# A change to a kernel

A Trainium2 kernel in Tile for eight cores. Each change is traced through the code before it is run; then its result is given, and at the end why.

## The inputs

From the reference program:

~~~python
kernel_name = 'mk_seq_preln_d1_jaxref_r8_34bab7'
~~~

The reference program's inputs, by name, type and shape, before any split over the cores:

~~~text
L0_attn_x: bfloat16 [2, 2048, 128]
L0_attn_in_W: bfloat16 [128, 128]
L0_attn_in_b: bfloat16 [128]
L0_attn_log_dt: bfloat16 [128]
L0_attn_C: bfloat16 [128, 32, 2]
L0_attn_log_A_real: bfloat16 [128, 32]
L0_attn_A_imag: bfloat16 [128, 32]
L0_attn_D_skip: bfloat16 [128]
L0_attn_glu_W: bfloat16 [256, 128]
L0_attn_glu_b: bfloat16 [256]
L0_attn_out_W: bfloat16 [128, 128]
L0_attn_out_b: bfloat16 [128]
L0_ffn_router_w: bfloat16 [128, 14]
L0_ffn_rms_w: bfloat16 [14, 128]
L0_ffn_w1: bfloat16 [14, 128, 256]
L0_ffn_w2: bfloat16 [14, 256, 128]
L0_ffn_rms_w_s: bfloat16 [2, 128]
L0_ffn_w1_s: bfloat16 [2, 128, 256]
L0_ffn_w2_s: bfloat16 [2, 256, 128]
~~~

## The kernel

This version passes the check below.

~~~python
from contextlib import ExitStack
import numpy as np
import ml_dtypes
from concourse import bass, mybir
F32 = mybir.dt.float32
BF = mybir.dt.bfloat16
ALU = mybir.AluOpType
AF = mybir.ActivationFunctionType
PI = float(np.pi)
MAGIC = 1.5 * 2.0 ** 23
LN_EPS = 1e-5
RMS_EPS = 1.1920929e-07
EPS = 1e-9
def input_shard_spec():
    c = ("core_a", "core_b", "hbm")
    return {
        "L0_attn_log_dt": (c,),
        "L0_attn_C": (c, None, None),
        "L0_attn_log_A_real": (c, None),
        "L0_attn_A_imag": (c, None),
        "L0_attn_D_skip": (c,),
        "L0_attn_x": (("core_a",), ("core_b", "hbm"), None),
    }
def kernel(tc, ins, outs):
    nc = tc.nc
    I = {k[3:]: v for k, v in ins.items()}
    out = outs[0]
    V, A, P, T, SP = nc.vector, nc.scalar, nc.gpsimd, nc.tensor, nc.sync
    A.preload_act_table_set("natural_log_exp_and_others")
    cb = np.zeros((128, 384), np.float32)
    cb[:, 0:128] = np.eye(128)
    cb[:, 128:256] = np.arange(128)[None, :] >= np.arange(128)[:, None]
    cb[:, 256:384] = np.eye(128)[:, np.arange(128).reshape(64, 2).T.reshape(-1)]
    c_bf = nc.inline_tensor(cb.astype(ml_dtypes.bfloat16))
    ET = mybir.EngineType
    with ExitStack() as stack:
        sb = stack.enter_context(tc.sbuf_pool(name="sb", bufs=1))
        ps = stack.enter_context(tc.psum_pool(name="ps", bufs=1))
        stack.enter_context(tc.manual_schedule(engines={ET.PE, ET.Activation, ET.DVE, ET.Pool}))
        def S(shape, dt, name):
            return sb.tile(shape, dt, name=name)
        def PT(shape, dt, name):
            return ps.tile(shape, dt, name=name, tag="t", bufs=2)
        pf_stack = ExitStack()
        pf = pf_stack.enter_context(tc.psum_pool(name="pf", bufs=1))
        def PM(shape, name):
            return pf.tile(shape, F32, name=name, tag="m", bufs=4)
        def tn(name, s=(4,)):
            return S([128] + list(s), F32, name)
        xt = S([128, 4, 128], BF, "xt")
        SP.dma_start(out=xt[:, 0:2, :], in_=I["attn_x"][0, 0:256].rearrange("(p i) d -> p i d", i=2))
        ldt = S([128, 16], BF, "ldt")
        A.dma_start(out=ldt[:], in_=I["attn_log_dt"][:].partition_broadcast(128))
        A.dma_start(out=xt[:, 2:4, :], in_=I["attn_x"][0, 256:512].rearrange("(c p) d -> p c d", c=2))
        lar = S([128, 4], BF, "lar")
        SP.dma_start(out=lar[:], in_=I["attn_log_A_real"][:].rearrange("(g h) n -> (h n) g", h=4))
        aim = S([128, 4], BF, "aim")
        P.dma_start(out=aim[:], in_=I["attn_A_imag"][:].rearrange("(g h) n -> (h n) g", h=4))
        Cc = S([128, 4, 2], BF, "Cc")
        cbf = S([128, 384], BF, "cbf")
        SP.dma_start(out=cbf[:], in_=c_bf[:])
        ident = cbf[:, 0:128]
        evenodd = cbf[:, 256:384]
        cmask = cbf[:, 128:256]
        inw = S([128, 128], BF, "inw")
        A.dma_start(out=inw[:], in_=I["attn_in_W"][:])
        SP.dma_start(out=Cc[:], in_=I["attn_C"][:].rearrange("(g h) n t -> (h n) g t", h=4))
        inb = S([1, 128], BF, "inb")
        SP.dma_start(out=inb[:], in_=I["attn_in_b"][:].unsqueeze(0))
        rmsn = S([16, 128], BF, "rmsn")
        SP.dma_start(out=rmsn[0:14, :], in_=I["ffn_rms_w"][:])
        SP.dma_start(out=rmsn[14:16, :], in_=I["ffn_rms_w_s"][:])
        Dbc = S([128, 16], BF, "Dbc")
        SP.dma_start(out=Dbc[:], in_=I["attn_D_skip"][:].partition_broadcast(128))
        w1 = S([128, 16, 256], BF, "w1")
        w2 = S([128, 16, 256], BF, "w2")
        SP.dma_start(out=w1[:, 14:16, :], in_=I["ffn_w1_s"][:].rearrange("e d f -> d e f"))
        SP.dma_start(out=w1[:, 0:14, :], in_=I["ffn_w1"][:].rearrange("e d f -> d e f"))
        mi = S([128, 81], F32, "mi")
        P.iota(mi[:, 0:65], [[1, 65]], base=0, channel_multiplier=0, allow_small_or_imprecise_dtypes=True)
        P.iota(mi[:, 65:81], [[128, 16]], base=0, channel_multiplier=0, allow_small_or_imprecise_dtypes=True)
        ms = S([128, 129], F32, "ms")
        P.iota(ms[:], [[1, 129]], base=-64, channel_multiplier=0, allow_small_or_imprecise_dtypes=True)
        epsb = S([128, 3], F32, "epsb")
        V.memset(epsb[:, 2:3], RMS_EPS * LN_EPS / (1 + RMS_EPS))
        V.memset(epsb[:, 0:1], LN_EPS)
        V.memset(epsb[:, 1:2], -PI / 2)
        mhalf = S([128, 5], F32, "mhalf")
        V.memset(mhalf[:], -0.5)
        ones = S([1, 512], BF, "ones")
        V.memset(ones[:], 1.0)
        onem = S([128, 128], BF, "onem")
        V.memset(onem[:], 1.0 / 128)
        gpad = S([128, 4, 4, 32], BF, "gpad")
        V.memset(gpad[:], 0.0)
        zcs = S([128, 4, 16], F32, "zcs")
        zsn = S([128, 2, 4, 16], F32, "zsn")
        d0 = S([128, 4, 4, 16], F32, "d0")
        Z = S([128, 257], F32, "Z")
        P.memset(zcs[:], 0.0)
        P.memset(zsn[:], 0.0)
        P.memset(d0[:], 0.0)
        P.memset(Z[:, 0:1], 0.0)
        U = S([128, 8, 64], BF, "U")
        Ysend = S([128, 8, 64], BF, "Ysend")
        Yr = S([128, 8, 64], BF, "Yr")
        fin = [S([128, w_], BF, "fin%d" % k) for k, w_ in enumerate((256, 128, 128))]
        allo = [S([128, 8, 256], BF, "allo0")] + [S([64, 8, 2, 128], BF, "allo%d" % c) for c in (1, 2)]
        cc = stack.enter_context(tc.collective(replica_groups=[list(range(8))], shared_outs=[U[:], Yr[:], allo[0][:], allo[1][:], allo[2][:]], sems=6))
        s1, s2, *s3 = cc.sems
        dt = tn("dt")
        for h in range(4):
            A.activation(dt[32 * h:32 * h + 32, :], ldt[32 * h:32 * h + 32, h::4], AF.Exp)
        ear = tn("ear")
        A.activation(ear[:], lar[:], AF.Exp)
        st1 = S([128, 4, 6], F32, "st1")
        mv1 = S([128, 4, 2], F32, "mv1")
        nal = tn("nal")
        P.tensor_tensor(nal[:], ear[:], dt[:], op=ALU.mult)
        th = tn("th")
        ph = S([128, 4, 81], F32, "ph")
        for i in range(4):
            if i == 2:
                V.scalar_tensor_tensor(th[:], aim[:], 1.0 / (2 * PI), dt[:], op0=ALU.mult, op1=ALU.mult)
                V.tensor_tensor(ph[:], mi[:].unsqueeze(1).to_broadcast([128, 4, 81]), th[:].unsqueeze(2).to_broadcast([128, 4, 81]), op=ALU.mult)
            V.bn_stats(out=st1[:, i, :], in_=xt[:, i, :])
        for i in range(4):
            V.bn_aggr(out=mv1[:, i, :], in_=st1[:, i, :])
        d1, d2, den, rd, pr_, pi_, k1, k2, k3, k4 = (tn(n) for n in ["d1", "d2", "den", "rd", "pr_", "pi_", "k1", "k2", "k3", "k4"])
        P.tensor_tensor(d2[:], aim[:], aim[:], op=ALU.mult)
        P.tensor_tensor(d1[:], ear[:], ear[:], op=ALU.mult)
        P.tensor_tensor(den[:], d1[:], d2[:], op=ALU.add)
        lnv = tn("lnv")
        rs1 = tn("rs1")
        ep = S([128, 4, 129], F32, "ep")
        for g in range(4):
            A.activation(ep[:, g, :], ms[:], AF.Exp, scale=nal[:, g:g + 1])
            if g == 2:
                A.activation(lnv[:], mv1[:, :, 1], AF.Ln, bias=epsb[:, 0:1])
            if g == 3:
                A.activation(rs1[:], lnv[:], AF.Exp, scale=-0.5)
        kk = S([128, 4, 81], F32, "kk")
        f = S([128, 2, 4, 81], F32, "f")
        V.reciprocal(rd[:], den[:])
        V.tensor_scalar(kk[:], ph[:], MAGIC, MAGIC, op0=ALU.add, op1=ALU.subtract)
        inwT = S([128, 128], BF, "inwT")
        wt_ps = PT([128, 128], BF, "wt_ps")
        T.transpose(wt_ps[:], inw[:], ident)
        V.tensor_copy(inwT[:], wt_ps[:])
        V.tensor_tensor(f[:, 0], ph[:], kk[:], op=ALU.subtract)
        xn = S([128, 4, 128], BF, "xn")
        def norm1(i):
            V.tensor_scalar(xn[:, i, :], xt[:, i, :], mv1[:, i, 0:1], rs1[:, i:i + 1], op0=ALU.subtract, op1=ALU.mult)
        for i in range(4):
            norm1(i)
        V.scalar_tensor_tensor(f[:, 1], f[:, 0], -1.0, f[:, 0], op0=ALU.mult, op1=ALU.max)
        sc = S([128, 2, 4, 81], F32, "sc")
        TW = 6.2831845
        A.activation(sc[:, 0], f[:, 0], AF.Sin, scale=TW)
        A.activation(sc[:, 1], f[:, 1], AF.Sin, scale=TW, bias=epsb[:, 1:2])
        sn, nc_ = sc[:, 0], sc[:, 1]
        u_ps = PM([128, 512], "u_ps")
        T.matmul(u_ps[:], lhsT=ones[:, 0:128], rhs=inb[:].unsqueeze(1).to_broadcast([1, 4, 128]), start=True, stop=False, skip_group_check=True)
        xnT_ps = PT([128, 512], BF, "xnT_ps")
        for i in range(4):
            T.transpose(xnT_ps[:, 128 * i:128 * i + 128], xn[:, i, :], ident)
        xnT = S([128, 512], BF, "xnT")
        def order(nat, half):
            v = nat[:, 256 * half:256 * half + 256]
            return v.rearrange("d (p i) -> d i p", i=2) if half == 0 else v.rearrange("d (c q s) -> d c s q", c=2, s=2)
        V.tensor_copy(order(xnT, 0), xnT_ps[:, 0:256].rearrange("d (i p) -> d i p", i=2))
        V.tensor_copy(xnT[:, 256:512], xnT_ps[:, 256:512])
        for c in range(4):
            T.matmul(u_ps[:, c * 128:(c + 1) * 128], lhsT=xnT[:, c * 128:(c + 1) * 128], rhs=inwT[:], start=False, stop=True, skip_group_check=True)
        us = S([128, 8, 64], BF, "us")
        A.copy(us[:].rearrange("p s (h c) -> p c (s h)", c=4), u_ps[:].rearrange("p (c x) -> p c x", c=4))
        P.tensor_tensor(pr_[:], ear[:], rd[:], op=ALU.mult)
        P.tensor_tensor(pi_[:], aim[:], rd[:], op=ALU.mult)
        c2 = tn("c2", (4, 2))
        P.tensor_scalar(c2[:], Cc[:], 2.0, 0.0, op0=ALU.mult, op1=ALU.add)
        P.tensor_tensor(k1[:], c2[:, :, 1], pi_[:], op=ALU.mult)
        P.tensor_tensor(k2[:], c2[:, :, 0], pr_[:], op=ALU.mult)
        P.tensor_tensor(k3[:], c2[:, :, 0], pi_[:], op=ALU.mult)
        P.tensor_tensor(k4[:], c2[:, :, 1], pr_[:], op=ALU.mult)
        KC, MC, Mx = (tn(n, (2, 4)) for n in ["KC", "MC", "Mx"])
        P.tensor_tensor(KC[:, 0, :], k1[:], k2[:], op=ALU.subtract)
        P.tensor_tensor(KC[:, 1, :], k3[:], k4[:], op=ALU.add)
        P.tensor_tensor(MC[:], KC[:], ep[:, :, 63].unsqueeze(1).to_broadcast([128, 2, 4]), op=ALU.mult)
        P.tensor_copy(Mx[:, 0, :], MC[:, 1, :])
        P.tensor_scalar(Mx[:, 1, :], MC[:, 0, :], -1.0, 0.0, op0=ALU.mult, op1=ALU.add)
        r, nr = tn("r"), tn("nr")
        P.tensor_tensor(r[:], ep[:, :, 0], ep[:, :, 0], op=ALU.mult)
        P.tensor_scalar(nr[:], r[:], -1.0, 0.0, op0=ALU.mult, op1=ALU.add)
        P.tensor_copy(d0[:, :, :, 1:16], r[:].unsqueeze(1).unsqueeze(3).to_broadcast([128, 4, 4, 15]))
        Er = S([128, 4, 129], BF, "Fr")
        Ei = S([128, 4, 129], BF, "Fi")
        P.tensor_tensor(Ei[:, :, 0:64], ep[:, :, 0:64], sn[:, :, 64:0:-1], op=ALU.mult)
        rcs = S([128, 4, 16], F32, "rcs")
        rsn = S([128, 2, 4, 16], F32, "rsn")
        rb = r[:].unsqueeze(2).to_broadcast([128, 4, 16])
        nrb = nr[:].unsqueeze(2).to_broadcast([128, 4, 16])
        P.tensor_tensor(rcs[:], nc_[:, :, 65:81], nrb, op=ALU.mult)
        P.tensor_tensor(rsn[:, 0], sn[:, :, 65:81], rb, op=ALU.mult)
        w1_, w2_, w3_ = (tn(n, (2, 4)) for n in ["w1_", "w2_", "w3_"])
        Cv = tn("Cv", (3, 4))
        V.tensor_tensor(w1_[:], MC[:], nc_[:, :, 1].unsqueeze(1).to_broadcast([128, 2, 4]), op=ALU.mult)
        V.tensor_tensor(w2_[:], Mx[:], sn[:, :, 1].unsqueeze(1).to_broadcast([128, 2, 4]), op=ALU.mult)
        V.scalar_tensor_tensor(Er[:, :, 0:64], ep[:, :, 0:64], -1.0, nc_[:, :, 64:0:-1], op0=ALU.mult, op1=ALU.mult)
        V.tensor_tensor(w3_[:], w2_[:], w1_[:], op=ALU.subtract)
        V.scalar_tensor_tensor(Ei[:, :, 64:129], ep[:, :, 64:129], -1.0, sn[:, :, 0:65], op0=ALU.mult, op1=ALU.mult)
        V.tensor_tensor(Cv[:, 0:2, :], w3_[:], KC[:], op=ALU.subtract)
        V.tensor_tensor(Cv[:, 2, :], KC[:, 0, :], w3_[:, 0, :], op=ALU.subtract)
        V.scalar_tensor_tensor(Er[:, :, 64:129], ep[:, :, 64:129], -1.0, nc_[:, :, 0:65], op0=ALU.mult, op1=ALU.mult)
        Gr, Gi, t1, t2, t3 = ([S([128, 128], d_, n + str(g)) for g in range(4)] for n, d_ in (("Gr", BF), ("Gi", BF), ("t1", F32), ("t2", F32), ("t3", F32)))
        def t2_(g):
            P.tensor_scalar(t2[g][:], Ei[:, g, 128:0:-1], Cv[:, 2, g:g + 1], 0.0, op0=ALU.mult, op1=ALU.add)
        inc = cc.remote_dma_broadcast_einops(U[:], us[:], remote_sem=s1, rearrange="R P S F -> S P R F")
        cc.wait_inc(s1, inc, acquire=[U[:]])
        for g in range(4):
            t2_(g)
        P.tensor_tensor(rsn[:, 1], sn[:, :, 65:81], nrb, op=ALU.mult)
        P.tensor_copy(w2[0:1, 0, 0:1], us[0:1, 0, 0:1])
        P.tensor_copy(w2[0:1, 14, 0:1], us[0:1, 0, 0:1])
        gluw = S([128, 2, 128], BF, "gluw")
        SP.dma_start(out=gluw[:], in_=I["attn_glu_W"][:].rearrange("(t p) d -> p t d", t=2))
        outw = S([128, 128], BF, "outw")
        SP.dma_start(out=outw[:], in_=I["attn_out_W"][:])
        glub = S([128, 3], BF, "glub")
        SP.dma_start(out=glub[:, 0:2], in_=I["attn_glu_b"][:].rearrange("(k p) -> p k", k=2))
        SP.dma_start(out=glub[:, 2:3], in_=I["attn_out_b"][:].unsqueeze(1))
        rtw = S([128, 14], BF, "rtw")
        SP.dma_start(out=rtw[:], in_=I["ffn_router_w"][:])
        outb = S([1, 128], BF, "outb")
        SP.dma_start(out=outb[:], in_=I["attn_out_b"][:].unsqueeze(0))
        SP.dma_start(out=w2[:, 14:16, :], in_=I["ffn_w2_s"][:].rearrange("e (p k) d -> p e (k d)", k=2))
        SP.dma_start(out=w2[:, 0:14, :], in_=I["ffn_w2"][:].rearrange("e (p k) d -> p e (k d)", k=2))
        FT_ps = [PT([128, 4, 128], BF, "FT_ps%d" % k) for k in range(2)]
        FT = [S([128, 4, 128], BF, "FT%d" % k) for k in range(2)]
        for k, E_ in ((1, Ei), (0, Er)):
            for g in range(4):
                T.transpose(FT_ps[k][:, g, :], E_[:, g, 0:128], ident)
        for g in range(4):
            A.activation(t1[g][:], Ei[:, g, 128:0:-1], AF.Copy, scale=Cv[:, 1, g:g + 1])
            if g == 1:
                A.copy(FT[1][:], FT_ps[1][:])
                A.copy(FT[0][:], FT_ps[0][:])
        P.tensor_scalar(t3[3][:], Er[:, 3, 128:0:-1], Cv[:, 0, 3:4], 0.0, op0=ALU.mult, op1=ALU.add)
        P.tensor_tensor(Gr[3][:], t1[3][:], t3[3][:], op=ALU.add)
        for w_, g in ("r0", "i0", "r1", "i1", "i2", "i3", "r2"):
            g = int(g)
            if w_ == "r":
                V.scalar_tensor_tensor(Gr[g][:], Er[:, g, 128:0:-1], Cv[:, 0, g:g + 1], t1[g][:], op0=ALU.mult, op1=ALU.add)
            else:
                V.scalar_tensor_tensor(Gi[g][:], Er[:, g, 128:0:-1], Cv[:, 1, g:g + 1], t2[g][:], op0=ALU.mult, op1=ALU.add)
        A.mul(zcs[:, :, 1:16], nc_[:, :, 66:81], -1.0)
        A.copy(zsn[:, 1, :, 1:16], sn[:, :, 66:81])
        A.mul(zsn[:, 0, :, 1:16], sn[:, :, 66:81], -1.0)
        def Uc(ch):
            return U[:].rearrange("p r (h c) -> p r h c", c=4)[:, :, ch, :]
        S_ps = PT([128, 2, 2, 4, 16], F32, "S_ps")
        for ri in (1, 0):
            for g in range(4):
                for h in range(4):
                    T.matmul(S_ps[32 * h:32 * h + 32, ri, :, g, :], lhsT=FT[ri][:, g, 32 * h:32 * h + 32], rhs=Uc(4 * g + h),
                             start=(ri == 1 and g == 0), stop=True, skip_group_check=True, tile_position=(0, 32 * h))
        DU = S([128, 8, 16, 4], BF, "DU")
        P.tensor_tensor(DU[:], U[:].rearrange("p r (h c) -> p r h c", c=4), Dbc[:].unsqueeze(1).unsqueeze(3).to_broadcast([128, 8, 16, 4]), op=ALU.mult)
        wp = PT([128, 3, 128], BF, "wp")
        for k in range(2):
            T.transpose(wp[:, k, :], gluw[:, k, :], ident)
        T.transpose(wp[:, 2, :], outw[:], ident)
        gluwT = S([128, 2, 128], BF, "gluwT")
        A.copy(gluwT[:], wp[:, 0:2, :])
        outwT = S([128, 128], BF, "outwT")
        A.copy(outwT[:], wp[:, 2, :])
        xa, xc = tn("xa"), tn("xc")
        P.tensor_scalar(xa[:], rs1[:], 1.0, 1.0, op0=ALU.mult, op1=ALU.add)
        P.tensor_tensor(xc[:], mv1[:, :, 0], rs1[:], op=ALU.mult)
        K0 = [S([128, 4, 128], BF, "K0%d" % h) for h in range(4)]
        kps = [PM([128, 4, 128], "kp%d" % h) for h in range(4)]
        for g in range(4):
            for t_, (F_, G_) in enumerate(((Er, Gr), (Ei, Gi))):
                for h in range(4):
                    pr = slice(32 * h, 32 * h + 32)
                    T.matmul(kps[h][:, g, :], lhsT=F_[pr, g, 0:128], rhs=G_[g][pr, :], start=(t_ == 0 and g == 0), stop=(t_ == 1),
                             skip_group_check=True, tile_position=(32 * h, 0))
        def mask_pool(h):
            A.copy(K0[h][:], kps[h][:])
            P.affine_select(K0[h][:], K0[h][:], [[0, 4], [1, 128]], ALU.is_ge, 0.0, base=0, channel_multiplier=-1)
        mask_pool(0)
        mask_pool(1)
        mask_pool(2)
        A.copy(K0[3][:], kps[3][:])
        xp = [ps.tile([128, 2, 128], F32, name="x1_%d" % k, tag="x%d" % k, bufs=1) for k in range(2)]
        def preload(s_, first=False):
            for k in range(2):
                T.matmul(xp[k][:].rearrange("p i d -> p (i d)"), lhsT=(ident, evenodd)[k], rhs=s_[:, 2 * k:2 * k + 2, :].rearrange("p i d -> p (i d)"), start=first, stop=False, skip_group_check=True)
        def preload_t(s_, first=False):
            for i in range(4):
                T.matmul(xT[i // 2][:, 128 * (i % 2):128 * (i % 2) + 128], lhsT=s_[:, i, :], rhs=(ident, evenodd)[i // 2], start=first and i % 2 == 0, stop=False, skip_group_check=True)
        for k in range(2):
            T.matmul(xp[k][:], lhsT=ones[:, 0:128], rhs=outb[:].unsqueeze(1).to_broadcast([1, 2, 128]), start=True, stop=False, skip_group_check=True)
        rp = PT([128, 16], BF, "rp")
        T.transpose(rp[:], rmsn[:], ident[0:16, 0:16])
        rms = S([128, 16], F32, "rms")
        A.copy(rms[:], rp[:])
        rm_ps = PT([128, 14], F32, "rm_ps")
        T.matmul(rm_ps[:], lhsT=onem[:], rhs=rtw[:], start=True, stop=True)
        Sv = S_ps[:].rearrange("p a b g c -> p a b (g c)")
        q1 = S([128, 2, 2, 64], F32, "q1")
        q2 = S([128, 2, 2, 64], F32, "q2")
        V.tensor_tensor(q1[:].rearrange("p a b x -> p (a b) x"), S_ps[:].rearrange("p a b g c -> p (a b) (g c)"),
                        rcs[:].rearrange("p g c -> p (g c)").unsqueeze(1).to_broadcast([128, 4, 64]), op=ALU.mult)
        V.tensor_tensor(q2[:], Sv[:, ::-1], rsn[:].rearrange("p a g c -> p a (g c)").unsqueeze(2).to_broadcast([128, 2, 2, 64]), op=ALU.mult)
        q3 = S([128, 256], F32, "q3")
        V.tensor_tensor(q3[:], q1[:].rearrange("p a b x -> p (a b x)"), q2[:].rearrange("p a b x -> p (a b x)"), op=ALU.add)
        V.tensor_tensor_scan(Z[:, 1:257], d0[:].rearrange("p k g c -> p (k g c)"), q3[:], 0.0, op0=ALU.mult, op1=ALU.add)
        Zv = Z[:, 0:256].rearrange("p (a b x) -> p a b x", a=2, b=2)
        z1 = S([128, 2, 2, 64], F32, "z1")
        z2 = S([128, 2, 2, 64], F32, "z2")
        V.tensor_tensor(z1[:].rearrange("p a b x -> p (a b) x"), Zv.rearrange("p a b x -> p (a b) x"),
                        zcs[:].rearrange("p g c -> p (g c)").unsqueeze(1).to_broadcast([128, 4, 64]), op=ALU.mult)
        V.tensor_tensor(z2[:], Zv[:, ::-1], zsn[:].rearrange("p a g c -> p a (g c)").unsqueeze(2).to_broadcast([128, 2, 2, 64]), op=ALU.mult)
        H = S([128, 2, 2, 4, 16], BF, "H")
        V.tensor_tensor(H[:].rearrange("p a b g c -> p (a b g c)"), z1[:].rearrange("p a b x -> p (a b x)"), z2[:].rearrange("p a b x -> p (a b x)"), op=ALU.add)
        V.tensor_tensor(K0[3][:], K0[3][:], cmask.unsqueeze(1).to_broadcast([128, 4, 128]), op=ALU.mult)
        rtwc = S([128, 14], F32, "rtwc")
        V.tensor_tensor(rtwc[:], rtw[:], rm_ps[:], op=ALU.subtract)
        y_ps = [PM([128, 128], "y_ps%d" % h) for h in range(4)]
        def yo(h, g):
            return y_ps[h][:].rearrange("p (t g) -> p g t", g=4)[:, g, :]
        for h in range(4):
            T.matmul(y_ps[h][:].rearrange("p (r c g) -> p r c g", c=4, g=4), lhsT=ident, rhs=DU[:].rearrange("p r (g h) c -> p h r c g", h=4)[:, h], start=True, stop=False, skip_group_check=True)
        for h in range(4):
            for g in range(4):
                T.matmul(yo(h, g), lhsT=K0[h][:, g, :], rhs=Uc(4 * g + h), start=False, stop=False, skip_group_check=True)
        for t_, (G_, a_) in enumerate(((Gr, 0), (Gi, 1))):
            for g in range(4):
                for h in range(4):
                    pr = slice(32 * h, 32 * h + 32)
                    T.matmul(yo(h, g), lhsT=G_[g][pr, :], rhs=H[pr, a_, :, g, :], start=False, stop=(t_ == 1), skip_group_check=True, tile_position=(32 * h, 0))
        ysv = Ysend[:].rearrange("p s (g h c) -> p h s c g", g=4, h=4)
        for h in range(4):
            A.activation(ysv[:, h], y_ps[h][:].rearrange("p (s c g) -> p s c g", c=4, g=4), AF.Gelu)
        inc = cc.remote_dma_broadcast_einops(Yr[:], Ysend[:], remote_sem=s2, rearrange="R P S F -> S P R F")
        cc.wait_inc(s2, inc, acquire=[Yr[:]])
        A.activation(mhalf[:, 4:5], mhalf[:, 4:5], AF.Sigmoid)
        xh, xl = (S([128, 4, 128], BF, n) for n in ["xh", "xl"])
        xf = S([128, 4, 128], F32, "xf")
        for t_ in (xh, xf):
            for i in range(4):
                V.tensor_scalar(t_[:, i, :], xt[:, i, :], xa[:, i:i + 1], xc[:, i:i + 1], op0=ALU.mult, op1=ALU.subtract)
        P.tensor_tensor(xl[:], xf[:], xh[:], op=ALU.subtract)
        preload(xh)
        for e, eng in [(14, V), (15, V), (0, V), (1, V), (2, V), (3, A), (4, A), (5, A), (6, P), (7, P), (8, P), (9, P), (10, P), (11, P), (12, P), (13, P)]:
            if eng is A:
                A.activation(w1[:, e, :], w1[:, e, :], AF.Copy, scale=rms[:, e:e + 1])
            else:
                eng.tensor_scalar(w1[:, e, :], w1[:, e, :], rms[:, e:e + 1], 1.0, op0=ALU.mult, op1=ALU.mult)
        gA, gB, gC = PM([128, 256], "gA"), PM([128, 256], "gB"), PM([128, 2, 256], "gC")
        gl = [(gB[:], gA[:]), (gC[:, 0], gC[:, 1])]
        xT = [PM([128, 256], "xT0"), ps.tile([128, 256], F32, name="xT1", tag="t", bufs=2)]
        wdst = [gA]
        def warm(n, cols=128):
            for _ in range(n):
                T.matmul(wdst[0][:, 0:cols], lhsT=ident, rhs=xnT[:, 0:cols], start=True, stop=True, skip_group_check=True)
        glubf = S([128, 3], F32, "glubf")
        V.tensor_copy(glubf[:], glub[:])
        preload_t(xh, True)
        warm(9)
        yT_ps = PT([128, 512], BF, "yT_ps")
        for c in range(4):
            T.transpose(yT_ps[:, 128 * c:128 * c + 128], Yr[:].rearrange("p s (h c) -> p c (s h)", c=4)[:, c, :], ident)
        yT, y2, tg, xTs, hh_, hT = ([S([128, 2, 128], d_, n + str(k)) for k in range(2)] for n, d_ in (("yT", BF), ("y2", BF), ("tg", F32), ("xTs", F32), ("hh", BF), ("hT", BF)))
        def flat(t_):
            return t_[:].rearrange("d i p -> d (i p)")
        V.tensor_copy(yT[0][:], order(yT_ps, 0))
        V.tensor_copy(yT[1][:].rearrange("d c (s q) -> d c s q", s=2), order(yT_ps, 1))
        preload(xl)
        for k in range(2):
            for z in (1, 0):
                T.matmul(gl[k][z], lhsT=gluwT[:, z, :], rhs=flat(yT[k]), start=(z >= k), stop=True, skip_group_check=True)
            A.activation(flat(tg[k]), gl[k][1], AF.Sigmoid, bias=glubf[:, 1:2])
        preload_t(xl)
        warm(8)
        for k in range(2):
            V.scalar_tensor_tensor(flat(y2[k]), gl[k][0], glubf[:, 0:1], flat(tg[k]), op0=ALU.add, op1=ALU.mult)
            T.matmul(xT[k][:], lhsT=outwT[:], rhs=flat(y2[k]), start=False, stop=True, skip_group_check=True)
            for j in range(2):
                T.matmul(xp[k][:, j, :], lhsT=y2[k][:, j, :], rhs=outwT[:], start=False, stop=False, skip_group_check=True)
        A.preload_act_table_set("natural_log_exp_and_others")
        V.tensor_scalar(flat(xTs[0]), xT[0][:], glubf[:, 2:3], None, op0=ALU.add)
        A.activation(flat(xTs[1]), xT[1][:], AF.Identity, bias=glubf[:, 2:3])
        mv2 = S([128, 4, 2], F32, "mv2")
        st2 = S([128, 4, 6], F32, "st2")
        for k in range(2):
            for j in range(2):
                V.bn_stats(out=st2[:, 2 * k + j, :], in_=xp[k][:, j, :])
        for i in range(4):
            V.bn_aggr(out=mv2[:, i, :], in_=st2[:, i, :])
        lnv2 = S([128, 2, 4], F32, "lnv2")
        rr, ri2 = (S([128, 4], F32, n) for n in ["rr", "ri2"])
        A.activation(lnv2[:, 0], mv2[:, :, 1], AF.Ln, bias=epsb[:, 2:3])
        A.activation(lnv2[:, 1], mv2[:, :, 1], AF.Ln, bias=epsb[:, 0:1])
        A.activation(ri2[:], lnv2[:, 0], AF.Exp, scale=-0.5)
        A.activation(rr[:], lnv2[:, 1], AF.Exp, scale=-0.5)
        warm(5)
        lg1, lg0 = PT([128, 2, 14], F32, "lg1"), PT([128, 2, 14], F32, "lg0")
        lg = (lg0, lg1)
        for i in range(4):
            T.matmul(lg[i // 2][:, i % 2, :], lhsT=xTs[i // 2][:, i % 2, :], rhs=rtwc[:], start=True, stop=True)
        nm2, nb2 = tn("nm2", (1,)), tn("nb2", (1,))
        P.tensor_scalar(nm2[:], mv2[:, 1, 0:1], -1.0, 0.0, op0=ALU.mult, op1=ALU.add)
        P.tensor_tensor(nb2[:], nm2[:], ri2[:, 1:2], op=ALU.mult)
        hT_ps = [None, None]
        warm(24)
        def norm2(k, *js):
            for j in js:
                V.tensor_scalar(hh_[k][:, j, :], xp[k][:, j, :], mv2[:, 2 * k + j, 0:1], ri2[:, 2 * k + j:2 * k + j + 1], op0=ALU.subtract, op1=ALU.mult)
        def turn(k):
            hT_ps[k] = PT([128, 2, 128], BF, "hT_ps")
            for j in range(2):
                T.transpose(hT_ps[k][:, j, :], hhb[:] if (k, j) == (0, 1) else hh_[k][:, j, :], ident)
        m8 = S([128, 4, 8], F32, "m8")
        sel = S([128, 4, 14], F32, "sel")
        dl, dls, ee = (S([128, 4, 15], F32, n) for n in ["dl", "dls", "ee"])
        def sel_(k):
            V.tensor_tensor(sel[:, 2 * k:2 * k + 2, :], lg[k][:], m8[:, 2 * k:2 * k + 2, 1:2].to_broadcast([128, 2, 14]), op=ALU.is_ge)
        for k in range(2):
            for j in range(2):
                V.max(m8[:, 2 * k + j, :], lg[k][:, j, :])
            V.tensor_tensor(dl[:, 2 * k:2 * k + 2, 0:14], lg[k][:], m8[:, 2 * k:2 * k + 2, 0:1].to_broadcast([128, 2, 14]), op=ALU.subtract)
            if k == 0:
                sel_(0)
        norm2(0, 0)
        hhb = S([128, 128], BF, "hhb")
        A.activation(hhb[:], xp[0][:, 1, :], AF.Identity, scale=ri2[:, 1:2], bias=nb2[:])
        sel_(1)
        V.tensor_tensor(dl[:, :, 14:15], m8[:, :, 1:2], m8[:, :, 0:1], op=ALU.subtract)
        V.tensor_tensor(dls[:], dl[:], rr[:].unsqueeze(2).to_broadcast([128, 4, 15]), op=ALU.mult)
        turn(0)
        A.activation(ee[:], dls[:], AF.Exp)
        A.activation(mhalf[:, 4:5], ee[:, 0, 14:15], AF.Silu)
        SHUF = 8
        GATE_DMA = [(0, 8, 14), (1, 0, 6), (1, 6, 14)]
        gb = {}
        for e in range(0, SHUF, 2):
            t_ = S([128, 2, 256], BF, "gs%d" % e)
            gb[0, e] = (t_, 0)
        gd = []
        for n, (k, e0, e1) in enumerate(GATE_DMA):
            gd.append(S([128, e1 - e0, 256], BF, "gd%d" % n))
            for e in range(e0, e1, 2):
                gb[k, e] = (gd[n], e - e0)
        gT = [S([128, 256], BF, "gT%d" % k) for k in range(2)]
        gscr = [nc.dram_tensor("gscr%d" % k, [14, 256], BF) for k in range(2)]
        def gates_a():
            es = S([128, 4, 14], F32, "es")
            zz, e2, dn = tn("zz"), tn("e2"), tn("dn")
            V.tensor_reduce(zz[:], ee[:, :, 0:14], axis=mybir.AxisListType.X, op=ALU.add)
            V.tensor_copy(hT[0][:], hT_ps[0][:])
            V.tensor_scalar(e2[:], ee[:, :, 14], 1.0, None, op0=ALU.add)
            V.scalar_tensor_tensor(dn[:], zz[:], EPS, e2[:], op0=ALU.mult, op1=ALU.add)
            V.tensor_tensor(es[:], ee[:, :, 0:14], sel[:], op=ALU.mult)
            V.reciprocal(dn[:], dn[:])
            V.tensor_tensor(gpad[:, :, :, 0:14], es[:].unsqueeze(2).to_broadcast([128, 4, 4, 14]), dn[:].unsqueeze(2).unsqueeze(3).to_broadcast([128, 4, 4, 14]), op=ALU.mult)
            norm2(1, 0, 1)
        def gates_b():
            gT_ps = PT([128, 4, 128], F32, "gT_ps")
            for i in range(4):
                T.matmul(gT_ps[:, i, :], lhsT=gpad[:, i].rearrange("p q e -> p (q e)"), rhs=ident, start=True, stop=True)
            for k in range(2):
                V.tensor_copy(gT[k][:], gT_ps[:, 2 * k:2 * k + 2, :].rearrange("p i t -> p (i t)"))
                SP.dma_start(out=gscr[k][:, :], in_=gT[k][0:14, :])
                if k == 0:
                    shuffle(0)
            for n, (k, e0, e1) in enumerate(GATE_DMA):
                SP.dma_start(out=gd[n][:], in_=gscr[k][e0:e1, :].partition_broadcast(128))
        def shuffle(e):
            t_ = gb[0, e][0]
            for j in range(2):
                V.stream_shuffle(t_[:, j, :].bitcast(F32), gT[0][:].bitcast(F32), [e + j] * 32)
        routed = [(2 * j, 2 * j + 1) for j in range(7)]
        pairs = [(14, 15)] + routed + routed + [(14, 15)]
        acts, gated = {}, set()
        def up(m):
            k, n = divmod(m, 8)
            hk = flat(hT[k])
            h1 = ph1.tile([128, 2, 2, 256], F32, name="h1", tag="h", bufs=2)
            for j, e in enumerate(pairs[m]):
                for z in range(2):
                    T.matmul(h1[:, j, z], lhsT=w1[:, e, z::2], rhs=hk, start=True, stop=True)
            act = acts[m] = sb.tile([128, 2, 2, 256], BF, name="act", tag="act", bufs=16)
            if m == 15:
                for j in range(2):
                    A.activation(act[:, j], h1[:, j], AF.Silu)
            else:
                A.activation(act[:], h1[:], AF.Silu)
        def gate(m):
            k, n = divmod(m, 8)
            ea, eb = pairs[m]
            if ea == 14 or m in gated:
                return
            gated.add(m)
            if k == 0 and 0 < ea < SHUF:
                shuffle(ea)
            t_, o_ = gb[k, ea]
            V.tensor_tensor(acts[m][:], acts[m][:], t_[:, o_:o_ + 2, :].unsqueeze(2).to_broadcast([128, 2, 2, 256]), op=ALU.mult)
        dst = [None] * 4
        def down(m, js=(0, 1)):
            k, n = divmod(m, 8)
            gate(m)
            act = acts[m]
            for i in js:
                if dst[2 * k + i] is None:
                    dst[2 * k + i] = ps.tile([128, 128], F32, name="xq", tag="x0", bufs=1)[:] if k + i == 2 else xp[k][:, i, :]
            for j, e in enumerate(pairs[m]):
                for z in range(2):
                    for i in js:
                        T.matmul(dst[2 * k + i], lhsT=act[:, j, z, 128 * i:128 * i + 128], rhs=w2[:, e, 128 * z:128 * z + 128],
                                 start=(k + i == 2 and n == 0 and j + z == 0), stop=(n == 7 and j == 1 and z == 1), skip_group_check=True)
        def store(c):
            if c == 0:
                V.tensor_copy(fin[0][:], xp[0][:].rearrange("p i d -> p (i d)"))
            elif c == 1:
                V.tensor_copy(fin[1][:], dst[2])
            else:
                V.tensor_tensor(fin[2][:], dst[3], x1c[:], op=ALU.add)
            if c == 0:
                inc = cc.remote_dma_broadcast_einops(allo[0][:], fin[0][:], remote_sem=s3[0], repeat="R P F -> S P R F")
                cc.wait_inc(s3[0], inc, acquire=[allo[0][:]])
                SP.dma_start(out=ov0, in_=allo[0][:])
                return
            sl = [slice(64 // c * q, 64 // c * (q + 1)) for q in range(c)]
            incs = [0] * c
            for q, q_ in enumerate(sl):
                for s_ in range(2):
                    incs[q] += cc.remote_dma_broadcast_einops(allo[c][q_, :, s_, :], fin[c][64 * s_ + q_.start:64 * s_ + q_.stop, :], remote_sem=s3[c + q], repeat="R P F -> S P R F")
            for q, q_ in enumerate(sl):
                cc.wait_inc(s3[c + q], incs[q], acquire=[allo[c][q_]])
                (SP, A)[q % 2].dma_start(out=ov1[c - 1][q_], in_=allo[c][q_].rearrange("q r s d -> q r (s d)"))
        ov0 = out[:].rearrange("b (r h p i) d -> h p (b r) (i d)", r=4, h=2, p=128, i=2)[0]
        ov1 = out[:].rearrange("b (r h c q s) d -> h c q (b r) (s d)", r=4, h=2, c=2, q=64, s=2)[1]
        pf_stack.close()
        ph1 = stack.enter_context(tc.psum_pool(name="ph1", bufs=1))
        x1c = S([128, 128], F32, "x1c")
        plan = ("ga u0 u1 gb g1 u2 d0 u3 d1 u4 x1 t1 u5 d2 u6 d3 u7 p4 u8 q4 p5 u9 q5 p6 u10 q6 u11 d7 s0 u12 p8 u13 p9 p10 u14 p11 u15 p12 q8 p13 q9 p14 p15 s1 q10 q11 q12 q13 q14 q15 s2").split()
        for p_ in plan:
            if p_ == "t1":
                turn(1)
                V.tensor_copy(hT[1][:], hT_ps[1][:])
            elif p_ == "x1":
                A.copy(x1c[:], xp[1][:, 1, :])
            elif p_ == "ga":
                gates_a()
            elif p_ == "gb":
                gates_b()
            else:
                {"p": lambda m: down(m, (0,)), "q": lambda m: down(m, (1,)), "u": up, "d": down, "s": store, "t": turn, "g": gate, "w": warm}[p_[0]](int(p_[1:]))
                if p_[0] == "u" and int(p_[1:]) >= 4:
                    gate(int(p_[1:]) - 2)
                    gate(int(p_[1:]) - 1)
~~~

## The check

Each version is built for the chip and then run in the instruction-level simulator with its race detector on. The run must end, and the outputs must be finite and agree with the reference within bounds. A version can fail by a data race, a semaphore race, a deadlock, NaN or inf, wrong values, a read of memory that it has not written, or a refusal by the build. The simulator fills memory that was never written with NaN and refuses most reads of bytes that still belong to an earlier tile. Tile gives a tile its slot at its first write; tiles of one tag take their slots in the order in which the code first writes them, while other ready work may be reordered; a deadlock over slots is found when the kernel is built. The race detector takes semaphore waits and drains, with what follows from them, as order. Queue order serves between TensorE's matmuls and transposes, except in the row-tile case below; on another engine it does not order a compute instruction's write after an earlier compute instruction's read, whatever the distance. It also counts as data races, when nothing orders them, two engines on one PSUM bank and 32-partition quadrant, reads included; two matmuls from different row tiles of one tiling mode into one bank and quadrant; and two Pool instructions in which different Q7 cores both read or both write the same 16 partitions, the cores being counted from each operand's start partition. A wait on an engine's compute instruction covers its earlier compute instructions. Most reads of SBUF or PSUM bytes last written under another tensor's name are refused, padding included.

## Change 1, to the kernel above

~~~diff
--- before.py
+++ after.py
@@ -91,8 +91,9 @@
         V.memset(ones[:], 1.0)
         onem = S([128, 128], BF, "onem")
         V.memset(onem[:], 1.0 / 128)
-        gpad = S([128, 4, 4, 32], BF, "gpad")
-        V.memset(gpad[:], 0.0)
+        gpad = [S([128, 2, 4, 32], BF, "gpad%d" % k) for k in range(2)]
+        for k in range(2):
+            V.memset(gpad[k][:], 0.0)
         zcs = S([128, 4, 16], F32, "zcs")
         zsn = S([128, 2, 4, 16], F32, "zsn")
         d0 = S([128, 4, 4, 16], F32, "d0")
@@ -391,56 +392,58 @@
         A.preload_act_table_set("natural_log_exp_and_others")
         V.tensor_scalar(flat(xTs[0]), xT[0][:], glubf[:, 2:3], None, op0=ALU.add)
         A.activation(flat(xTs[1]), xT[1][:], AF.Identity, bias=glubf[:, 2:3])
-        mv2 = S([128, 4, 2], F32, "mv2")
-        st2 = S([128, 4, 6], F32, "st2")
+        mv2 = [S([128, 2, 2], F32, "mv2%d" % k) for k in range(2)]
+        st2 = [S([128, 2, 6], F32, "st2%d" % k) for k in range(2)]
+        lnv2 = [S([128, 2, 2], F32, "lnv2%d" % k) for k in range(2)]
+        rr, ri2 = ([S([128, 2], F32, n + str(k)) for k in range(2)] for n in ["rr", "ri2"])
         for k in range(2):
             for j in range(2):
-                V.bn_stats(out=st2[:, 2 * k + j, :], in_=xp[k][:, j, :])
-        for i in range(4):
-            V.bn_aggr(out=mv2[:, i, :], in_=st2[:, i, :])
-        lnv2 = S([128, 2, 4], F32, "lnv2")
-        rr, ri2 = (S([128, 4], F32, n) for n in ["rr", "ri2"])
-        A.activation(lnv2[:, 0], mv2[:, :, 1], AF.Ln, bias=epsb[:, 2:3])
-        A.activation(lnv2[:, 1], mv2[:, :, 1], AF.Ln, bias=epsb[:, 0:1])
-        A.activation(ri2[:], lnv2[:, 0], AF.Exp, scale=-0.5)
-        A.activation(rr[:], lnv2[:, 1], AF.Exp, scale=-0.5)
+                V.bn_stats(out=st2[k][:, j, :], in_=xp[k][:, j, :])
+            for j in range(2):
+                V.bn_aggr(out=mv2[k][:, j, :], in_=st2[k][:, j, :])
+            A.activation(lnv2[k][:, 0], mv2[k][:, :, 1], AF.Ln, bias=epsb[:, 2:3])
+            A.activation(lnv2[k][:, 1], mv2[k][:, :, 1], AF.Ln, bias=epsb[:, 0:1])
+            A.activation(ri2[k][:], lnv2[k][:, 0], AF.Exp, scale=-0.5)
+            A.activation(rr[k][:], lnv2[k][:, 1], AF.Exp, scale=-0.5)
         warm(5)
         lg1, lg0 = PT([128, 2, 14], F32, "lg1"), PT([128, 2, 14], F32, "lg0")
         lg = (lg0, lg1)
         for i in range(4):
             T.matmul(lg[i // 2][:, i % 2, :], lhsT=xTs[i // 2][:, i % 2, :], rhs=rtwc[:], start=True, stop=True)
         nm2, nb2 = tn("nm2", (1,)), tn("nb2", (1,))
-        P.tensor_scalar(nm2[:], mv2[:, 1, 0:1], -1.0, 0.0, op0=ALU.mult, op1=ALU.add)
-        P.tensor_tensor(nb2[:], nm2[:], ri2[:, 1:2], op=ALU.mult)
+        P.tensor_scalar(nm2[:], mv2[0][:, 1, 0:1], -1.0, 0.0, op0=ALU.mult, op1=ALU.add)
+        P.tensor_tensor(nb2[:], nm2[:], ri2[0][:, 1:2], op=ALU.mult)
+        lgs = S([128, 2, 14], F32, "lgs")
+        A.copy(lgs[:], lg1[:])
         hT_ps = [None, None]
-        warm(24)
+        warm(9)
         def norm2(k, *js):
             for j in js:
-                V.tensor_scalar(hh_[k][:, j, :], xp[k][:, j, :], mv2[:, 2 * k + j, 0:1], ri2[:, 2 * k + j:2 * k + j + 1], op0=ALU.subtract, op1=ALU.mult)
+                V.tensor_scalar(hh_[k][:, j, :], xp[k][:, j, :], mv2[k][:, j, 0:1], ri2[k][:, j:j + 1], op0=ALU.subtract, op1=ALU.mult)
         def turn(k):
             hT_ps[k] = PT([128, 2, 128], BF, "hT_ps")
             for j in range(2):
                 T.transpose(hT_ps[k][:, j, :], hhb[:] if (k, j) == (0, 1) else hh_[k][:, j, :], ident)
-        m8 = S([128, 4, 8], F32, "m8")
-        sel = S([128, 4, 14], F32, "sel")
-        dl, dls, ee = (S([128, 4, 15], F32, n) for n in ["dl", "dls", "ee"])
-        def sel_(k):
-            V.tensor_tensor(sel[:, 2 * k:2 * k + 2, :], lg[k][:], m8[:, 2 * k:2 * k + 2, 1:2].to_broadcast([128, 2, 14]), op=ALU.is_ge)
-        for k in range(2):
+        m8, sel, dl, dls, ee, es = ([S([128, 2, w_], F32, n + str(k)) for k in range(2)] for n, w_ in (("m8", 8), ("sel", 14), ("dl", 15), ("dls", 15), ("ee", 15), ("es", 14)))
+        zz, e2, dn = ([tn(n + str(k), (2,)) for k in range(2)] for n in ("zz", "e2", "dn"))
+        def top(k, src):
             for j in range(2):
-                V.max(m8[:, 2 * k + j, :], lg[k][:, j, :])
-            V.tensor_tensor(dl[:, 2 * k:2 * k + 2, 0:14], lg[k][:], m8[:, 2 * k:2 * k + 2, 0:1].to_broadcast([128, 2, 14]), op=ALU.subtract)
-            if k == 0:
-                sel_(0)
+                V.max(m8[k][:, j, :], src[:, j, :])
+        def diff(k, eng, src):
+            eng.tensor_tensor(dl[k][:, :, 0:14], src[:], m8[k][:, :, 0:1].to_broadcast([128, 2, 14]), op=ALU.subtract)
+            eng.tensor_tensor(dl[k][:, :, 14:15], m8[k][:, :, 1:2], m8[k][:, :, 0:1], op=ALU.subtract)
+            eng.tensor_tensor(sel[k][:], src[:], m8[k][:, :, 1:2].to_broadcast([128, 2, 14]), op=ALU.is_ge)
+            eng.tensor_tensor(dls[k][:], dl[k][:], rr[k][:].unsqueeze(2).to_broadcast([128, 2, 15]), op=ALU.mult)
+        def spread(k, eng):
+            eng.tensor_tensor(gpad[k][:, :, :, 0:14], es[k][:].unsqueeze(2).to_broadcast([128, 2, 4, 14]), dn[k][:].unsqueeze(2).unsqueeze(3).to_broadcast([128, 2, 4, 14]), op=ALU.mult)
+        top(0, lg0)
         norm2(0, 0)
         hhb = S([128, 128], BF, "hhb")
-        A.activation(hhb[:], xp[0][:, 1, :], AF.Identity, scale=ri2[:, 1:2], bias=nb2[:])
-        sel_(1)
-        V.tensor_tensor(dl[:, :, 14:15], m8[:, :, 1:2], m8[:, :, 0:1], op=ALU.subtract)
-        V.tensor_tensor(dls[:], dl[:], rr[:].unsqueeze(2).to_broadcast([128, 4, 15]), op=ALU.mult)
+        A.activation(hhb[:], xp[0][:, 1, :], AF.Identity, scale=ri2[0][:, 1:2], bias=nb2[:])
+        diff(0, V, lg0)
         turn(0)
-        A.activation(ee[:], dls[:], AF.Exp)
-        A.activation(mhalf[:, 4:5], ee[:, 0, 14:15], AF.Silu)
+        A.activation(ee[0][:], dls[0][:], AF.Exp)
+        A.activation(mhalf[:, 4:5], ee[0][:, 0, 14:15], AF.Silu)
         SHUF = 8
         GATE_DMA = [(0, 8, 14), (1, 0, 6), (1, 6, 14)]
         gb = {}
@@ -455,27 +458,43 @@
         gT = [S([128, 256], BF, "gT%d" % k) for k in range(2)]
         gscr = [nc.dram_tensor("gscr%d" % k, [14, 256], BF) for k in range(2)]
         def gates_a():
-            es = S([128, 4, 14], F32, "es")
-            zz, e2, dn = tn("zz"), tn("e2"), tn("dn")
-            V.tensor_reduce(zz[:], ee[:, :, 0:14], axis=mybir.AxisListType.X, op=ALU.add)
+            V.tensor_reduce(zz[0][:], ee[0][:, :, 0:14], axis=mybir.AxisListType.X, op=ALU.add)
+            V.tensor_scalar(e2[0][:], ee[0][:, :, 14], 1.0, None, op0=ALU.add)
             V.tensor_copy(hT[0][:], hT_ps[0][:])
-            V.tensor_scalar(e2[:], ee[:, :, 14], 1.0, None, op0=ALU.add)
-            V.scalar_tensor_tensor(dn[:], zz[:], EPS, e2[:], op0=ALU.mult, op1=ALU.add)
-            V.tensor_tensor(es[:], ee[:, :, 0:14], sel[:], op=ALU.mult)
-            V.reciprocal(dn[:], dn[:])
-            V.tensor_tensor(gpad[:, :, :, 0:14], es[:].unsqueeze(2).to_broadcast([128, 4, 4, 14]), dn[:].unsqueeze(2).unsqueeze(3).to_broadcast([128, 4, 4, 14]), op=ALU.mult)
-            norm2(1, 0, 1)
-        def gates_b():
-            gT_ps = PT([128, 4, 128], F32, "gT_ps")
-            for i in range(4):
-                T.matmul(gT_ps[:, i, :], lhsT=gpad[:, i].rearrange("p q e -> p (q e)"), rhs=ident, start=True, stop=True)
-            for k in range(2):
-                V.tensor_copy(gT[k][:], gT_ps[:, 2 * k:2 * k + 2, :].rearrange("p i t -> p (i t)"))
-                SP.dma_start(out=gscr[k][:, :], in_=gT[k][0:14, :])
-                if k == 0:
-                    shuffle(0)
-            for n, (k, e0, e1) in enumerate(GATE_DMA):
-                SP.dma_start(out=gd[n][:], in_=gscr[k][e0:e1, :].partition_broadcast(128))
+            V.scalar_tensor_tensor(dn[0][:], zz[0][:], EPS, e2[0][:], op0=ALU.mult, op1=ALU.add)
+            V.tensor_tensor(es[0][:], ee[0][:, :, 0:14], sel[0][:], op=ALU.mult)
+            V.reciprocal(dn[0][:], dn[0][:])
+            spread(0, V)
+        def gates_t(k):
+            gT_ps = PT([128, 2, 128], F32, "gT_ps%d" % k)
+            for i in range(2):
+                T.matmul(gT_ps[:, i, :], lhsT=gpad[k][:, i].rearrange("p q e -> p (q e)"), rhs=ident, start=True, stop=True)
+            V.tensor_copy(gT[k][:], gT_ps[:].rearrange("p i t -> p (i t)"))
+            SP.dma_start(out=gscr[k][:, :], in_=gT[k][0:14, :])
+            if k == 0:
+                shuffle(0)
+            for n, (k_, e0, e1) in enumerate(GATE_DMA):
+                if k_ == k:
+                    SP.dma_start(out=gd[n][:], in_=gscr[k][e0:e1, :].partition_broadcast(128))
+        th, ua, ub, ze = (S([128, 2, w_], F32, n) for n, w_ in (("tanh", 15), ("ua", 15), ("ub", 15), ("ze", 1)))
+        def second(step):
+            if step == 0:
+                norm2(1, 0, 1)
+                top(1, lgs)
+                diff(1, P, lgs)
+            elif step == 1:
+                A.activation(th[:], dls[1][:], AF.Tanh, scale=0.5)
+                P.tensor_scalar(ub[:], th[:], -1.0, 1.0, op0=ALU.mult, op1=ALU.add)
+                P.tensor_scalar(ua[:], th[:], 1.0, 1.0, op0=ALU.mult, op1=ALU.add)
+                V.reciprocal(ub[:], ub[:])
+                P.tensor_tensor(ee[1][:], ua[:], ub[:], op=ALU.mult)
+                P.tensor_scalar(e2[1][:], ee[1][:, :, 14], 1.0, 1.0, op0=ALU.mult, op1=ALU.add)
+                P.tensor_tensor(es[1][:], ee[1][:, :, 0:14], sel[1][:], op=ALU.mult)
+            elif step == 2:
+                V.tensor_reduce(zz[1][:], ee[1][:, :, 0:14], axis=mybir.AxisListType.X, op=ALU.add)
+                V.scalar_tensor_tensor(dn[1][:], zz[1][:], EPS, e2[1][:], op0=ALU.mult, op1=ALU.add)
+                V.reciprocal(dn[1][:], dn[1][:])
+                spread(1, P)
         def shuffle(e):
             t_ = gb[0, e][0]
             for j in range(2):
@@ -544,7 +563,7 @@
         pf_stack.close()
         ph1 = stack.enter_context(tc.psum_pool(name="ph1", bufs=1))
         x1c = S([128, 128], F32, "x1c")
-        plan = ("ga u0 u1 gb g1 u2 d0 u3 d1 u4 x1 t1 u5 d2 u6 d3 u7 p4 u8 q4 p5 u9 q5 p6 u10 q6 u11 d7 s0 u12 p8 u13 p9 p10 u14 p11 u15 p12 q8 p13 q9 p14 p15 s1 q10 q11 q12 q13 q14 q15 s2").split()
+        plan = ("ga u0 u1 gb r0 g1 r1 u2 d0 u3 d1 g2 r2 u4 t1 u5 d2 G1 u6 d3 u7 d4 u8 p5 u9 q5 p6 u10 q6 u11 d7 s0 u12 p8 u13 p9 p10 u14 p11 u15 p12 q8 p13 q9 q10 p14 p15 s1 q11 q12 q13 q14 q15 s2").split()
         for p_ in plan:
             if p_ == "t1":
                 turn(1)
@@ -554,9 +573,9 @@
             elif p_ == "ga":
                 gates_a()
             elif p_ == "gb":
-                gates_b()
+                gates_t(0)
             else:
-                {"p": lambda m: down(m, (0,)), "q": lambda m: down(m, (1,)), "u": up, "d": down, "s": store, "t": turn, "g": gate, "w": warm}[p_[0]](int(p_[1:]))
+                {"r": second, "G": gates_t, "p": lambda m: down(m, (0,)), "q": lambda m: down(m, (1,)), "u": up, "d": down, "s": store, "t": turn, "g": gate, "w": warm}[p_[0]](int(p_[1:]))
                 if p_[0] == "u" and int(p_[1:]) >= 4:
                     gate(int(p_[1:]) - 2)
                     gate(int(p_[1:]) - 1)
~~~

### Trace

1. Hunks in order.
- `gpad` becomes two `[128, 2, 4, 32]` BF tiles, each memset on V.
- `mv2`, `st2`, `lnv2`, `rr`, `ri2` become per-half lists, with the statistics and Ln/Exp chain run per `k`.
- `lgs` is a new SBUF copy of `lg1` on A. `warm(24)` becomes `warm(9)`.
- `m8, sel, dl, dls, ee, es, zz, e2, dn` become per-half lists; `top`, `diff`, `spread` are new helpers. Only half 0 runs before the plan.
- `gates_a` handles half 0 only and loses `norm2(1, 0, 1)`. `gates_b` becomes `gates_t(k)` with one `[128, 2, 128]` F32 PSUM tile of tag `t`.
- `second(step)` is new, with tiles `th, ua, ub, ze`.
- The plan string is rewritten, and the dispatch gains `r` and `G`.

2. `gpad[k]`: written over all 32 columns by the memset, then over 0:14 by `spread`. `gates_t` reads `gpad[k][:, i]` as `p (q e)`, 4*32 = 128 columns, for i = 0, 1. The padding comes from the memset under the same name, so every byte read is written.

3. Statistics. For k=0, `st2[0][:, 0..1]` is written from `xp[0]`, aggregated into `mv2[0]`, then `lnv2[0]`, `ri2[0]`, `rr[0]` are `[128, 2]`. For k=1 the same names with index 1. `nm2` reads `mv2[0][:, 1, 0:1]`, formerly `mv2[:, 1, 0:1]`: the same token tile. `norm2(k, j)` uses `ri2[k][:, j:j + 1]`, formerly column 2k+j. The indices agree.

4. Does the `t` tag (bufs 2) lock up? The first-write order is lg0, lg1, hT_ps (turn 0), gT_ps0, hT_ps (turn 1), gT_ps1. The readers of lg0 are `top(0, lg0)` and `diff(0, V, lg0)`, both issued before `turn(0)`. The only reader of lg1 is `A.copy(lgs[:], lg1[:])`, also earlier. hT_ps of half 0 is released by `V.tensor_copy(hT[0][:], hT_ps[0][:])` in `ga`, before `t1`. gT_ps0 is released by the copy inside `gates_t(0)`, before `G1`. No release lies behind a later allocation, so there is no cycle here.

5. Engine legality. `diff(1, P, lgs)` has Pool read `lgs`, `m8[1]` and `rr[1]`, all in SBUF; the Trainium skill's PSUM page bars GpSimd from PSUM, and the copy into `lgs` is what keeps Pool out. `diff(0, V, lg0)` has one PSUM tensor input per instruction. `spread(1, P)` is SBUF only. All Pool operands of the change start at partition 0 over 128 partitions, so each core keeps its own 16. Whether Pool takes `is_ge` in `tensor_tensor`, the Trainium skill does not say.

6. `second`, by plan order. `r0`: V runs `norm2(1, 0, 1)` and `top(1, lgs)`; P writes `dl[1]` 0:14 and 14:15, `sel[1]`, `dls[1]`. `r1`: A takes Tanh of `dls[1]`; P writes `ub = 1 - t` and `ua = 1 + t`; V inverts `ub`; P writes `ee[1]`, `e2[1]`, `es[1]`. `r2`: V writes `zz[1]`, `dn[1]`; P spreads. (1+tanh(x/2))/(1-tanh(x/2)) equals exp(x), and `dls` is at most 0, so `ub` is at least 1 and the reciprocal is finite. The rebinding of `th` comes after the last use of the old `th`. `ze` is never read. Every chain goes forward across queues, so no cycle arises.

7. `norm2(1, 0, 1)` at `r0` reads `xp[1]`; the first matmul into `xp[1]` from `down` is `p8`, much later in the plan. `t1` follows `r0`, so `hh_[1]` is written before `turn(1)`. `u8` is the first up with k=1 and needs `hT[1]`, written at `t1`.

8. Gates. `g1` uses shuffle(0), done in `gates_t(0)`. `g2` has ea = 2 and runs `shuffle(2)` after `gT[0]`, with `acts[2]` from `u2`. `u10` runs gate(8), reading `gb[1, 0]` in `gd[1]`, loaded at `G1`, which precedes `u6`. These close.

9. Down coverage, by running the plan. Half 0: d0 d1 d2 d3 d4, p5 q5, p6 q6, d7: every m 0..7 for both columns. Half 1: p8..p15 in order, then s1; q8 q9 q10 q11 q12 q13 q14 q15, then s2. Nothing is missing among the matmuls.

10. Remaining plan tokens, against the old string. The old plan holds `u4 x1 t1`. The new one holds `u4 t1`. Is `x1` anywhere else in it? Reading through `ga u0 u1 gb r0 g1 r1 u2 d0 u3 d1 g2 r2 u4 t1 u5 d2 G1 u6 ... s2`: no `x1`. The branch `elif p_ == "x1": A.copy(x1c[:], xp[1][:, 1, :])` therefore never runs, and that is the only printed write of `x1c`.

11. Is `x1c` still read? `store(2)`, token `s2`, runs `V.tensor_tensor(fin[2][:], dst[3], x1c[:], op=ALU.add)`. `dst[3]` is set at q8 with k=1, i=1: k + i == 2, so it is a fresh `xq` tile of tag `x0`, started with `start=True`. It lacks the residual in `xp[1][:, 1, :]`, which `x1c` was to supply. No line of the diff writes `x1c` under that name: `second(0)` calls only `norm2`, `top`, `diff`. So `s2` reads a 128x128 F32 tile that nothing has written and that, having no first write, was never given data or a slot.

12. Weighing. The missing `x1` is certain on every schedule, since the read in `s2` is unconditional and the writer is absent. No earlier fault was found in slots, indices or order; the one open point is Pool's `is_ge`. The symptom should be named as a read of unwritten memory, whether at the build, which gives `x1c` no slot, or at the simulator. The forecast is failure by an unwritten read.

Verdict before the run: it reads memory that it has not written, or goes out of bounds (chance of passing: 3 in 100).

### Result

The version was refused by the build.

~~~text
AssertionError: tensor_tensor on nc.gpsimd: is_ge with in0 dt.float32, in1 dt.float32 and out dt.float32 has no Pool-engine datapath: with a floating-point out the Pool engine runs only pow, or add, subtract and mult on floating-point inputs (neuron-cc: NCC_IBIR766 "the Pool engine only supports pow/add/subtract/mult for float TensorTensor", or NCC_IXCG966 / NCC_IXCG083 when in0 is a 32- or 64-bit integer); use nc.vector.tensor_tensor
~~~

## Trying a fix

The message names a `tensor_tensor` on `nc.gpsimd` with `is_ge`, two float32 inputs and a float32 output; Pool runs only pow, add, subtract and mult there. `second(0)` calls `diff(1, P, lgs)`, and the new helper issues `eng.tensor_tensor(sel[k][:], src[:], ...)` with `op=ALU.is_ge`: `lgs`, `m8[1]` and `sel[1]` are all F32. Of the four instructions of `diff`, the other three are subtract or mult, and the remaining Pool float operations of the change are mult and add, so one line is at fault. The comparison can run on V, where half 0 already runs it; the rest of half 1 can stay on Pool. The refusal also hides the missing `x1` of steps 10 to 12: `s2` reads `x1c`, which nothing writes, so the plan needs that token back before `s2`.

~~~diff
--- before.py
+++ after.py
@@ -433,5 +433,5 @@
             eng.tensor_tensor(dl[k][:, :, 0:14], src[:], m8[k][:, :, 0:1].to_broadcast([128, 2, 14]), op=ALU.subtract)
             eng.tensor_tensor(dl[k][:, :, 14:15], m8[k][:, :, 1:2], m8[k][:, :, 0:1], op=ALU.subtract)
-            eng.tensor_tensor(sel[k][:], src[:], m8[k][:, :, 1:2].to_broadcast([128, 2, 14]), op=ALU.is_ge)
+            V.tensor_tensor(sel[k][:], src[:], m8[k][:, :, 1:2].to_broadcast([128, 2, 14]), op=ALU.is_ge)
             eng.tensor_tensor(dls[k][:], dl[k][:], rr[k][:].unsqueeze(2).to_broadcast([128, 2, 15]), op=ALU.mult)
         def spread(k, eng):
@@ -564,5 +564,5 @@
         ph1 = stack.enter_context(tc.psum_pool(name="ph1", bufs=1))
         x1c = S([128, 128], F32, "x1c")
-        plan = ("ga u0 u1 gb r0 g1 r1 u2 d0 u3 d1 g2 r2 u4 t1 u5 d2 G1 u6 d3 u7 d4 u8 p5 u9 q5 p6 u10 q6 u11 d7 s0 u12 p8 u13 p9 p10 u14 p11 u15 p12 q8 p13 q9 q10 p14 p15 s1 q11 q12 q13 q14 q15 s2").split()
+        plan = ("ga u0 u1 gb r0 g1 r1 u2 d0 u3 d1 g2 r2 u4 x1 t1 u5 d2 G1 u6 d3 u7 d4 u8 p5 u9 q5 p6 u10 q6 u11 d7 s0 u12 p8 u13 p9 p10 u14 p11 u15 p12 q8 p13 q9 q10 p14 p15 s1 q11 q12 q13 q14 q15 s2").split()
         for p_ in plan:
             if p_ == "t1":
~~~

V accepts `is_ge` on these float operands, as half 0 shows, and `sel[1]` then reaches Pool through an ordinary dependency. With `x1` after `u4`, the copy reads the finished residual in `xp[1]` before `p8` and fills `x1c` long before `s2`. No tile, bank or slot is added. What stays open is the Tanh form of the exponential, its rounding within the bounds, and the declared but unused `ze`; neither looks likely to fail. Chance of passing: 86 in 100.

The patched version passed the check.

The run confirms that V takes the comparison and that the build and simulator accept the plan with `x1`; the patched version was not run on a chip. The patch cures the fault for the check. It adds no tile, but the restored first write does give `x1c`, already declared, its slot. It gives up only Pool's share of one comparison for half 1, while the subtracts and the mult stay on Pool. The two hunks were tested together, so neither is proven alone, nor is the place after `u4` shown to be required.

## Why change 1 failed

The deciding rule comes from the message: what Pool's `tensor_tensor` may run depends on the operation and on the output type, and a comparison with a floating-point output lies outside it. In the passing kernel `sel_` fixed the engine with `V.tensor_tensor`. The second fault has its own rule: a tile needs a write before its read, and the token `x1` gave `x1c` its only one.

On a chip. The build refuses this version, so no program exists and nothing reaches a chip.

The trace in hindsight. Step 5 had the right question in hand, whether Pool takes `is_ge` in `tensor_tensor`. It left it open, and step 12 then ranked it below `x1c`, as though an unanswered legality question were weaker than a later fault.

Two printed facts pointed the other way. Every `P.tensor_tensor` of the passing kernel uses mult, add or subtract, and its only `tensor_tensor` with `is_ge` is on V. The Pool `affine_select` with `ALU.is_ge` is a different instruction and settles nothing. The order was visible too: `r0` is the fifth plan token and `s2` the last, so an operation check made as the code is built speaks at `r0` first.

Steps 10 and 11 hold: `x1c` had lost its writer. The patched version restores it and passes, but no run had the comparison on V with `x1` still missing, so the message for that fault was never shown.

Step 8 is off: `gate(8)` first runs after `u9`, which calls `gate(7)` and `gate(8)`; at `u10` it is already in `gated`. `G1` still precedes both. Step 3 misstates a shape: `lnv2[k]` is `[128, 2, 2]`, and only `ri2[k]` and `rr[k]` are `[128, 2]`. In step 5, `diff(0, V, lg0)` has at most one PSUM input per instruction: two of its four instructions read `lg0` and the other two read SBUF only. Nothing turns on these three slips.

To carry over. When a helper takes the engine as an argument, check each operation inside it against each engine passed: by this message, a float32 `tensor_tensor` with `is_ge` is refused on Pool while subtract and mult are accepted. When a plan string is rewritten, compare its tokens with the old ones, because a lost token such as `x1` can remove a tile's only writer.
